# Block-quantised gated feed-forward layer with masked low-rank weight and reordered columns

A Trainium2 kernel in raw Bass, and a series of changes to it. Each change is traced through the code, then its result is given.

The kernel normalises the rows of `x`, adds a product with a masked attention weight to them, and runs a gated feed-forward layer whose weights and activations are rounded to a few levels in blocks of 16. Rows go in 16 tiles of 128. Each tile passes through the stages of `Tile` on the vector engine, `magic` and the plain copies on the scalar engine, and transposes and matmuls on the tensor engine. The last 128 columns skip the rounding and are copied by `kept`, `b_kept` or, for `w_down`, a copy that raises `QD.kept`, and operands are split into a high and a low half for the matmuls. Buffers such as `small`, `ba` and `bq` alternate by parity, the banks of `ps` are shared between phases, and counting semaphores such as `QB.dq`, `a_acc` and `h_red` order all engines.

## The inputs

The reference program's inputs, by name, type and shape:

~~~text
L0_attn_data: float32 [2, 1024, 512]
L0_attn_weight: float32 [512, 512]
L0_attn_mask: int32 [512, 512]
L0_ffn_w_gate: float32 [1376, 512]
L0_ffn_w_up: float32 [1376, 512]
L0_ffn_w_down: float32 [512, 1376]
L0_ffn_mlp_output_scale: float32 [512]
L0_ffn_lr_A: float32 [512, 64]
L0_ffn_lr_B: float32 [64, 512]
L0_ffn_up_reorder_index: int32 [512]
L0_ffn_down_reorder_index: int32 [1376]
~~~

## The kernel

This version passes the check below. Parts that the changes do not touch are left out, as marked.

~~~python
from contextlib import ExitStack
import concourse.bass as bass
from concourse import mybir
F32 = mybir.dt.float32
F16 = mybir.dt.float16
I32 = mybir.dt.int32
U32 = mybir.dt.uint32
ALU = mybir.AluOpType
ACT = mybir.ActivationFunctionType
AX = mybir.AxisListType
RMAX = bass.bass_isa.ReduceOp.max
P = 128
BLOCK = 16
SELECT = 128
MASK_BLOCK = 32
EPS = 1e-5
TOP = 448.0
LEVEL = 6.0
TINY = 1e-12
XS = 256.0
EXPONENT = 0x7F800000
HALF_BIT = 0x00400000
STEP = 2.0 ** 22
FLOOR = 1.5 * STEP
W1_TOP = 1024.0
LOW_CLIP = TINY * LEVEL
HIGH_CLIP = TOP * LEVEL
def blocks(ap):
    return ap.rearrange("p (b j) -> p b j", j=BLOCK)
def positive(n):
    return not isinstance(n, int) or n > 0
def spread(ap, nb):
    return ap.unsqueeze(2).broadcast_to([P, nb, BLOCK])
def ffn_kernel(nc, x, w_attn, mask, w_gate, w_up, w_down, out_scale, lr_a, lr_b, up_index, down_index, out,
               wdt_dram, acc_dram, wt_dram, xt_dram):
    bsz, q_len, D = x.shape
    T = bsz * q_len
    F = w_gate.shape[0]
    R = lr_a.shape[1]
    NT = T // P
    KT = D // P
    FT = -(-F // P)
    FL = F - (FT - 1) * P
    FP = FT * P
    NW = 2 * FT
    QX = D - SELECT
    QH = F - SELECT
    NBX = QX // BLOCK
    NBH = QH // BLOCK
    NBF = F // BLOCK
    CH = [(c, min(512, F - c)) for c in range(0, F, 512)]
    CT = [-(-n // P) for _, n in CH]
    CJ = [2 * sum(CT[:c]) for c in range(3)]
    TILES = [(m, sum(CT[:c]) + f) for c in range(3) for m in range(2) for f in range(CT[c])]
    GROUPS = [(g, min(4, FT - g)) for g in range(0, FT, 4)]
    WG = [(CJ[c] + m * CT[c], CT[c], c) for c in range(3) for m in range(2)]
    NG = 4
    TG = T // NG
    PRODUCTS = [(2 * j + 2, 2 * j + 3) for j in range(5)] + [(12,), (13,), ()]
    SUMS = [(0, 1)] + PRODUCTS[:-1]
    assert NT == 16 and D == 512 and CT == [4, 4, 3] and len(GROUPS) == 3
    x_rows = x.rearrange("a s d -> (a s) d")
    out_rows = out.rearrange("a s d -> (a s) d").rearrange("(t p) d -> t p d", p=P)
    with ExitStack() as ctx:
        def sb(name, shape, dt):
            return ctx.enter_context(nc.sbuf_tensor(name, shape, dt))
        def sem(name):
            return ctx.enter_context(nc.semaphore(name))
        RH = sb("RH", [P, NT * F], F32)
        RW = sb("RW", [P, KT * NW * P], F32)
        RX = sb("RX", [P, NT * D], F32)
        RD = sb("RD", [P, FT * D], F32)
# ... lines 73 to 85 left out
        def scratch(n):
            nonlocal at
            at += n
            return RW[:, at - n:at]
# ... lines 90 to 140 left out
        osn = sb("osn", [P, KT], F32)
        kd = sb("kd", [P, 2, KT], F32)
        sc = sb("sc", [P, 56], F32)
        ps = ctx.enter_context(nc.psum_tensor("ps", [P, 8, 512], F32))
        flat = ps[:, :, :].rearrange("p b n -> p (b n)")
        names = iter(range(56))
        def scalar():
            n = next(names)
            return sc[:, n:n + 1]
        s_xl = [sem(f"x_loaded{g}") for g in range(4)]
        s_ix = sem("down_index_loaded")
        s_up = sem("up_index_loaded")
        s_aw = sem("attention_weights_loaded")
        s_os = sem("out_scale_loaded")
        s_wdl = sem("w_down_loaded")
        s_wl = sem("gate_up_gathered")
        s_pool = sem("pool_step")
        s_dix0 = sem("down_index_cleared")
        s_dc = sem("vector_chain")
        s_amax = [sem(f"amax_ready_{n}") for n in ("x", "w1", "os", "wg", "wu", "wd", "h")]
        s_gmax = [sem(f"gmax_ready_{n}") for n in ("x", "w1", "os", "wg", "wu", "wd", "h")]
        s_var, s_sqrt, s_norm = sem("variance_ready"), sem("sqrt_ready"), sem("norm_scales_ready")
        n_xs, n_mx, n_xT, n_hi, n_lo = (sem(f"norm_{s}") for s in ("rows", "max", "turned", "high", "low"))
        s_ident = sem("half_identity_ready")
        s_xst = [sem(f"x_turned_stored{g}") for g in range(NG)]
        s_xg = [sem(f"x_turned_gathered{g}") for g in range(NG)]
        s_wmax = sem("weight_row_max")
        s_wdm = sem("w_down_max")
        s_wT, s_wTc = sem("gate_up_turned"), sem("gate_up_copied")
        s_wTs = [sem(f"gate_up_stored{c}") for c in range(3)]
        s_wTg = [sem(f"gate_up_turned_gathered{c}") for c in range(3)]
        s_ms, s_mb, s_wm = sem("mask_row_sums"), sem("mask_block_sums"), sem("attn_weight_masked")
        s_wmT, s_at, s_atc = sem("attn_weight_turned"), sem("lr_a_turned"), sem("lr_a_copied")
        s_ab, s_abc = sem("low_rank_product"), sem("low_rank_copied")
        s_w1f, s_w1s = sem("attn_weight_summed"), sem("attn_scale_ready")
        s_w1h, s_w1l = sem("attn_weight_high"), sem("attn_weight_low")
        s_wdT, s_wdc = sem("w_down_turned"), sem("w_down_copied")
# ... lines 178 to 195 left out
        QW, QT, QD, QB = Quant("w"), Quant("x"), Quant("d"), Quant("h")
# ... lines 197 to 201 left out
        block = ctx.enter_context(nc.Block())
        def tile_of(ap, t):
            return ap[:, bass.ds(t, 1), :].rearrange("p a d -> p (a d)")
        def xhalf(t, s):
            return xt[:, :, s, bass.ds(t * P, P)]
        def wqtile(c, j, s):
            return wq[c][:, s, :, bass.ds((j - CJ[c]) * P, P)]
        def four(ap):
            return ap.rearrange("p (k n) -> p k n", n=P)
        wd_bounce = [xs[0], xs[1], spare[2], spare[3]]
        def w_bounce(g):
            j0, n, _ = WG[g]
            a = bounce if g == 0 else RH[:, (NT + WG[g - 1][0]) * D:(NT + WG[g - 1][0] + n) * D]
            return a[:, 0:n * D].rearrange("p (k n) -> p k n", k=KT)
        wd_stores = [len(range(p, FT, 4)) for p in range(4)]
        @block.sync
        def _(sp):
            sp.wait_ge(s_dix0, 1)
            sp.dma_start(dix[:, 0:FT - 1], down_index[0:(FT - 1) * P].rearrange("(f p) -> p f", p=P),
                         allow_slow_non_contiguous=True).then_inc(s_ix, 16)
            sp.dma_start(dix[0:FL, FT - 1:FT], down_index[(FT - 1) * P:F].rearrange("(p f) -> p f", f=1),
                         allow_slow_non_contiguous=True).then_inc(s_ix, 16)
            g = NT // 4
            for n in range(4):
                sp.dma_start(x_raw[:, n * g:(n + 1) * g, :],
                             x_rows[n * g * P:(n + 1) * g * P, :].rearrange("(t p) d -> p t d", p=P)
                             ).then_inc(s_xl[n], 16)
            sp.dma_start(mk.bitcast(I32).rearrange("p (c k) -> p c k", c=KT),
                         mask.rearrange("(c p) k -> p c k", p=P)).then_inc(s_aw, 16)
            sp.dma_start(aw, w_attn.rearrange("(c p) k -> p c k", p=P)).then_inc(s_aw, 16)
            sp.dma_start(lra, lr_a.rearrange("(k p) r -> p k r", p=P)).then_inc(s_aw, 16)
            sp.dma_start(lrb, lr_b).then_inc(s_aw, 16)
            sp.dma_start(uix[:, :], up_index.rearrange("(k p) -> p k", p=P),
# ... lines 235 to 238 left out
            def store_x(g):
                sp.wait_ge(n_lo, (g + 1) * NT // NG)
                for k in range(KT):
                    sp.dma_start(xt_dram[g][k * P:(k + 1) * P, :].rearrange("p (s n) -> p s n", s=2),
                                 xt[:, k, :, g * TG:(g + 1) * TG]).then_inc(s_xst[g], 16)
# ... lines 244 to 259 left out
            def store_acc(t):
                sp.wait_ge(a_acc, t + 1)
                sp.dma_start(acc_dram[bass.ds(t, 1)].rearrange("a p d -> p (a d)"), tile_of(x_raw, t)).then_inc(a_st, 16)
            for f in range(FT):
                n = P if f < FT - 1 else FL
# ... lines 265 to 272 left out
            def load(t, p):
                sp.dma_start(accb[p], acc_dram[bass.ds(t, 1)].rearrange("a p d -> p (a d)")).then_inc(b_ld[p], 16)
            def store(t, p):
                sp.wait_ge(b_out, t + 1)
                sp.dma_start(out_rows[bass.ds(t, 1)].rearrange("a p d -> p (a d)"), outb[p]).then_inc(b_st[p], 16)
# ... lines 278 to 306 left out
            def overall(n, src, dst):
                pool.wait_ge(s_amax[n], 1)
                g.partition_all_reduce(dst, src, P, RMAX).then_inc(s_gmax[n], 1)
            def gather(dst, src, index, done):
                g.indirect_dma_start(
                    out=dst, out_offset=None, in_=src,
                    in_offset=bass.IndirectOffsetOnAxis(ap=index.bitcast(U32), axis=0)).then_inc(done, 16)
            def gather_w(c):
                for k in range(KT):
                    gather(wt[c][:, k, :], wt_dram[c], uix[:, k:k + 1], s_wTg[c])
            def gather_x(n):
                pool.wait_ge(s_xst[n], 16 * KT)
                for k in range(KT):
                    gather(x_turned[n][:, k, :], xt_dram[n], uix[:, k:k + 1], s_xg[n])
# ... lines 321 to 346 left out
            def add(t, p, n):
                pool.wait_ge(b_sc, t + 1)
                pool.wait_ge(b_ld[p], 16 * n)
                g.tensor_tensor(outb[p], outb[p], accb[p], ALU.add).then_inc(b_out, 1)
# ... lines 351 to 353 left out
        def turn(dst, src):
            return nc.tensor.transpose(dst, src, ident[:, :])
        def turn4(dst, src):
            for k in range(KT):
                m = turn(dst[:, k * P:(k + 1) * P], src[:, k * P:(k + 1) * P])
            return m
        def three(dst, lh, ll, rh, rl, first, last):
            nc.tensor.matmul(dst, lh, rh, start=first, stop=False)
            nc.tensor.matmul(dst, lh, rl, start=False, stop=False)
            return nc.tensor.matmul(dst, ll, rh, start=False, stop=last)
        def xcol(t, s, k):
            return xt[:, k, s, bass.ds(t * P, P)]
        @block.tensor
        def _(pe):
            pe.wait_ge(s_pool, 7)
            def norm_T(t, p):
                pe.wait_ge(n_xs, t + 1)
                if positive(t - 1):
                    pe.wait_ge(n_lo, t - 1)
                turn4(ps[:, 5 + p, :], xs[p]).then_inc(n_xT, 1)
# ... lines 374 to 384 left out
            def w_first(j):
                turn4(ps[:, 5 + j % 2, :], w_raw[:, j, :]).then_inc(s_wT, 1)
# ... lines 387 to 420 left out
            def attn(t, p):
                if positive(t - 1):
                    pe.wait_ge(a_acc, t - 1)
                for k in range(KT):
                    m = three(ps[:, 3 + p, :], xcol(t, 0, k), xcol(t, 1, k), w1[:, 0, k, :], w1[:, 1, k, :],
                              k == 0, k == KT - 1)
                m.then_inc(a_mm, 1)
            def w_turn(j, p, bank):
                pe.wait_ge(w_rows, j + 1)
                turn4(ps[:, bank, :], ws[p]).then_inc(QW.P, 1)
            def turn_back(Z, j, src, bank):
                pe.wait_ge(Z.dq, j + 1)
                pe.wait_ge(Z.kept, j + 1)
                if positive(j):
                    pe.wait_ge(Z.lo, j)
                turn4(ps[:, bank, :], src).then_inc(Z.T, 1)
            def x_rows(t, g):
                if positive(t):
                    pe.wait_ge(QT.a, t)
                    pe.wait_ge(QT.kept, t)
                for k in range(KT):
                    for s in range(2):
                        col = bass.ds(s * TG + (t - g * NT // NG) * P, P)
                        m = nc.tensor.matmul(ps[:, 0, k * P:(k + 1) * P], x_turned[g][:, k, col], ident16[:, :],
                                             start=(s == 0), stop=(s == 1))
                m.then_inc(QT.P, 1)
            def gate_up(c, t, p):
                n = CH[c][1]
                u = NT * c + t
                bank = (2, 2, 0)[c] + 2 * p
                if positive(u - 1):
                    pe.wait_ge(h_mul, u - 1)
                if c == 0:
                    pe.wait_ge(QT.lo, t + 1)
                for m in range(2):
                    cols = slice(m * CT[c] * P, m * CT[c] * P + n)
                    for k in range(KT):
                        last = three(ps[:, bank + m, 0:n], xcol(t, 0, k), xcol(t, 1, k),
                                     wq[c][:, 0, k, cols], wq[c][:, 1, k, cols], k == 0, k == KT - 1)
                last.then_inc(h_mm, 1)
            pe.wait_ge(s_w1f, KT)
            pe.wait_ge(s_w1l, 1)
# ... lines 463 to 468 left out
            for j in range(J0):
                for t in PRODUCTS[j][:1]:
                    attn(t, t % 2)
                for f in range(2 * j, min(2 * j + 2, FT)):
                    wd_turn(f)
                pe.wait_ge(QW.kept, min(j + 1, J0 - 1))
                pe.wait_ge(QW.a, min(j + 1, J0 - 1))
                if j + 2 < J0:
                    w_turn(j + 2, j % 2, (0, 7)[j % 2])
                if j + 1 == J0:
                    pe.wait_ge(s_ident, 1)
                    pe.wait_ge(s_xg[0], 16 * KT)
                    x_rows(0, 0)
                    attn(NT - 2, 0)
                turn_back(QW, j, qd[j % 2], 1)
                for t in PRODUCTS[j][1:]:
                    attn(t, t % 2)
            x_rows(1, 0)
            attn(NT - 1, 1)
            pe.wait_ge(QW.lo, J0)
            turn_back(QT, 0, qd[0], 1)
            pe.wait_ge(a_acc, NT)
            pe.wait_ge(s_wdc, FT)
            def pair0(i, g=0, last=False):
                t = 2 * i
                j = i + J0
                if not last:
                    x_rows(t + 2, g)
                turn_back(QT, t + 1, qd[1], 1)
                pe.wait_ge(QW.a, j)
                pe.wait_ge(QW.kept, j)
                w_turn(j, 0, 7)
                gate_up(0, t, 0)
                if not last:
                    x_rows(t + 3, g)
                    turn_back(QT, t + 2, qd[0], 1)
                gate_up(0, t + 1, 1)
                turn_back(QW, j, qd[2], 6)
            pair0(0)
            for g in range(1, NG):
                pe.wait_ge(s_xg[g], 16 * KT)
                with pe.Fori(2 * g - 1, 2 * g + 1) as i:
# ... lines 511 to 513 left out
            def pair1(i, w=True):
                t = 2 * i
                j = i + J1
                if w:
                    pe.wait_ge(QW.a, j)
                    pe.wait_ge(QW.kept, j)
                    w_turn(j, 0, 7)
                gate_up(1, t, 0)
# ... lines 522 to 530 left out
            pe.wait_ge(QW.lo, NW)
            pe.wait_ge(QT.lo, NT)
            def turn_groups(Z, src, t, bank):
                for g, (f0, nf) in enumerate(GROUPS):
                    for f in range(f0, f0 + nf):
                        m = turn(ps[:, bank + g, (f - f0) * P:(f - f0 + 1) * P], src[:, f * P:(f + 1) * P])
                    m.then_inc(Z.T, 1)
            for c in range(KT):
# ... lines 539 to 545 left out
                for q in range(4):
                    gate_up(2, 4 * c + q, q % 2)
                pe.wait_ge(QD.dq, c + 1)
                pe.wait_ge(QD.kept, c + 1)
                turn_groups(QD, bq[0], c, 5)
            def down(t, p):
                pe.wait_ge(QB.lo, 3 * t + 3)
                if positive(t - 1):
                    pe.wait_ge(b_sc, t - 1)
# ... lines 555 to 559 left out
            def b_turn(t, p):
                pe.wait_ge(QB.dq, t + 1)
                pe.wait_ge(QB.kept, t + 1)
                turn_groups(QB, bq[p], t, 2 + 3 * p)
# ... lines 564 to 578 left out
        class Tile:
            def __init__(self, v, Z, t, src, nb, lo, hi, k, a, z, dq, sm, bmax=None):
                self.v, self.Z, self.t, self.src, self.nb = v, Z, t, src, nb
                self.lo, self.hi, self.k, self.a, self.z, self.dq, self.sm = lo, hi, k, a, z, dq, sm
                self.n = nb * BLOCK
                self.bmax = sm[:, 0, 0:nb] if bmax is None else bmax
            def maxima(self):
                self.v.wait_ge(self.Z.P, self.t + 1)
                nc.vector.tensor_reduce(self.bmax, blocks(self.src), AX.X, ALU.max,
                                        apply_absolute_value=True).then_inc(self.Z.bmax, 1)
            def clip(self, wait=True):
                if wait:
                    self.v.wait_ge(self.Z.bmax, self.t + 1)
                nc.vector.tensor_scalar(self.sm[:, 1, 0:self.nb], self.bmax, self.lo, self.hi,
                                        ALU.max, ALU.min).then_inc(self.Z.t, 1)
            def inverse(self):
                self.v.wait_ge(self.Z.t, self.t + 1)
                nc.vector.reciprocal(self.sm[:, 2, 0:self.nb], self.sm[:, 1, 0:self.nb]).then_inc(self.Z.iq, 1)
            def scaled(self):
                self.v.wait_ge(self.Z.iq, self.t + 1)
                parts = self.src if isinstance(self.src, list) else [self.src]
                at = 0
                for s in parts:
                    n = s.shape[-1]
                    b = at // BLOCK
                    m = nc.vector.scalar_tensor_tensor(
                        out=blocks(self.a[:, at:at + n]), in0=blocks(s), scalar=LEVEL,
                        in1=spread(self.sm[:, 2, b:b + n // BLOCK], n // BLOCK), op0=ALU.mult, op1=ALU.mult)
                    at += n
                m.then_inc(self.Z.a, 1)
            def exponent(self):
                self.v.wait_ge(self.Z.a, self.t + 1)
                nc.vector.tensor_scalar(self.z[:, 0:self.n].bitcast(I32), self.a[:, 0:self.n].bitcast(I32),
                                        EXPONENT, HALF_BIT, ALU.bitwise_and, ALU.bitwise_or).then_inc(self.Z.z, 1)
            def shifted(self):
                self.v.wait_ge(self.Z.r, self.t + 1)
                n = self.n
                nc.vector.scalar_tensor_tensor(out=self.a[:, 0:n], in0=self.z[:, 0:n], scalar=FLOOR,
                                               in1=self.a[:, 0:n], op0=ALU.add, op1=ALU.add).then_inc(self.Z.w, 1)
            def level(self):
                self.v.wait_ge(self.Z.w, self.t + 1)
                n = self.n
                nc.vector.scalar_tensor_tensor(out=self.a[:, 0:n], in0=self.z[:, 0:n], scalar=FLOOR,
                                               in1=self.a[:, 0:n], op0=ALU.add, op1=ALU.subtract,
                                               reverse1=True).then_inc(self.Z.q, 1)
            def dequantised(self):
                self.v.wait_ge(self.Z.q, self.t + 1)
                n = self.n
                nc.vector.scalar_tensor_tensor(out=blocks(self.dq[:, 0:n]), in0=blocks(self.a[:, 0:n]), scalar=self.k,
                                               in1=spread(self.sm[:, 1, 0:self.nb], self.nb), op0=ALU.mult,
                                               op1=ALU.mult).then_inc(self.Z.dq, 1)
            def head(self):
                self.maxima()
                self.clip()
                self.inverse()
                self.scaled()
                self.exponent()
            def tail(self):
                self.shifted()
                self.level()
                self.dequantised()
        def magic(act, Z, t, n, z):
            act.wait_ge(Z.z, t + 1)
            nc.scalar.activation(z[:, 0:n], z[:, 0:n], ACT.Relu, bias=nfloor, scale=STEP).then_inc(Z.r, 1)
        @block.vector
        def _(v):
            V = nc.vector
            steps = [0]
            def link(ins):
                steps[0] += 1
                ins.then_inc(s_dc, 1)
                v.wait_ge(s_dc, steps[0])
            V.memset(nfloor, -FLOOR).then_inc(s_norm, 1)
            for t in range(NT):
                if t % (NT // 4) == 0:
                    v.wait_ge(s_xl[t // (NT // 4)], 16)
                last = V.bn_stats(bst[:, t, :], x_raw[:, t, :])
            link(last)
            for t in range(NT):
                last = V.bn_aggr(mv[:, t, :], bst[:, t, :])
            link(last)
            link(V.tensor_scalar(rs[:, 0, :], mv[:, :, 1], EPS, None, ALU.add))
            V.tensor_copy(rs[:, 1, :], rs[:, 0, :]).then_inc(s_var, 1)
            v.wait_ge(s_sqrt, 1)
            link(V.reciprocal(rs[:, 2, :], rs[:, 1, :]))
# ... lines 664 to 669 left out
            def norm_max(t, p):
                v.wait_ge(n_xs, t + 1)
                V.tensor_reduce(amx[:, bass.ds(t, 1)], xs[p], AX.X, ALU.max, apply_absolute_value=True).then_inc(n_mx, 1)
            def norm_low(t, p):
                v.wait_ge(n_hi, t + 1)
                V.scalar_tensor_tensor(out=xhalf(t, 1), in0=four(ps[:, 5 + p, :]), scalar=XS, in1=xhalf(t, 0),
                                       op0=ALU.mult, op1=ALU.subtract).then_inc(n_lo, 1)
# ... lines 677 to 689 left out
            v.wait_ge(n_mx, NT)
            V.tensor_reduce(ax, amx[:, :], AX.X, ALU.max).then_inc(s_amax[0], 1)
            v.wait_ge(s_mb, 1)
            link(V.tensor_scalar(msum[:, 1, :], ps[:, 7, 0:nm], 0.0, None, ALU.is_gt))
# ... lines 694 to 698 left out
            def w_max(j):
                V.tensor_reduce(wmx[:, bass.ds(j, 1)], tile_of(w_raw, j), AX.X, ALU.max,
                                apply_absolute_value=True).then_inc(s_wmax, 1)
# ... lines 702 to 709 left out
            V.tensor_reduce(aw1, w1f.rearrange("p k n -> p (k n)"), AX.X, ALU.max,
                            apply_absolute_value=True).then_inc(s_amax[1], 1)
            v.wait_ge(s_os, 16)
            V.tensor_reduce(aos, osc[:, :], AX.X, ALU.max, apply_absolute_value=True).then_inc(s_amax[2], 1)
            with v.Fori(NW // 2, NW // 2 + 3) as i:
                w_max(i)
# ... lines 716 to 743 left out
            def acc(t, p):
                v.wait_ge(a_mm, t + 1)
                V.scalar_tensor_tensor(out=tile_of(x_raw, t), in0=ps[:, 3 + p, :], scalar=w1s, in1=tile_of(x_raw, t),
                                       op0=ALU.mult, op1=ALU.add).then_inc(a_acc, 1)
# ... lines 748 to 759 left out
            def low2(c, j, bank):
                v.wait_ge(QW.hi, j + 1)
                V.tensor_tensor(wqtile(c, j, 1), four(ps[:, bank, :]), wqtile(c, j, 0), ALU.subtract).then_inc(QW.lo, 1)
            def w_tile(j, b, bank):
                return Tile(v, QW, j, ps[:, bank, 0:QX], NBX, LOW_CLIP, HIGH_CLIP, 1.0 / LEVEL, qa[b], qz[b], qd[b],
                            small[b])
            def x_tile(t, p):
                return Tile(v, QT, t, ps[:, 0, 0:QX], NBX, lox, hix, k6x, qa[p], qz[p], qd[p], small[p])
# ... lines 768 to 804 left out
            def x_low(t):
                v.wait_ge(QT.hi, t + 1)
                V.tensor_tensor(xhalf(t, 1), four(ps[:, 1, :]), xhalf(t, 0), ALU.subtract).then_inc(QT.lo, 1)
            def h_mult(c, t, p):
                n = CH[c][1]
                u = NT * c + t
                v.wait_ge(h_silu, u + 1)
                V.scalar_tensor_tensor(out=tile_of(hc[c], t), in0=ps[:, (3, 3, 1)[c] + 2 * p, 0:n], scalar=xu,
                                       in1=tile_of(hc[c], t), op0=ALU.mult, op1=ALU.mult).then_inc(h_mul, 1)
            def h_max(c, t):
                at, n = CH[c]
                v.wait_ge(h_mul, NT * c + t + 1)
                V.tensor_reduce(hb[:, bass.ds(t, 1), at // BLOCK:(at + n) // BLOCK].rearrange("p a b -> p (a b)"),
                                blocks(tile_of(hc[c], t)), AX.X, ALU.max, apply_absolute_value=True).then_inc(h_red, 1)
            def pair0(i, first=False, last=False):
                t = 2 * i
                j = i + J0
                wtile = w_tile(j, 2, 7)
                new = None if last else x_tile(t + 2, 0)
                if new:
                    new.maxima()
                x_low(t + 1)
                if new:
                    new.clip()
                if not first:
                    low2(1, j - 1, 6)
                if new:
                    new.inverse()
                if not first:
                    h_mult(0, t - 1, 1)
                if new:
                    new.scaled()
                wtile.maxima()
                if new:
                    new.exponent()
                wtile.clip()
                wtile.inverse()
                wtile.scaled()
                if new:
                    new.shifted()
                    new.level()
                wtile.exponent()
                if new:
                    v.wait_ge(QT.T, t + 1)
                    new.dequantised()
                    new = x_tile(t + 3, 1)
                    new.maxima()
                wtile.shifted()
                if new:
                    new.clip()
                wtile.level()
                if new:
                    new.inverse()
                if not first:
                    v.wait_ge(QW.T, j)
                wtile.dequantised()
                if new:
                    new.scaled()
                    x_low(t + 2)
                    new.exponent()
                h_mult(0, t, 0)
                if new:
                    new.shifted()
                    new.level()
                    v.wait_ge(QT.T, t + 2)
                    new.dequantised()
            now, new = x_tile(0, 0), x_tile(1, 1)
            now.shifted()
            acc(NT - 2, 0)
            now.level()
            new.maxima()
            v.wait_ge(QW.T, J0 - 1)
            now.dequantised()
            new.clip()
            low2(0, J0 - 1, 1)
            new.inverse()
            acc(NT - 1, 1)
            new.scaled()
            new.exponent()
            x_low(0)
            new.shifted()
            new.level()
            v.wait_ge(QW.T, J0)
            new.dequantised()
            pair0(0, first=True)
            with v.Fori(1, NT // 2 - 1) as i:
                pair0(i)
            pair0(NT // 2 - 1, last=True)
            h_mult(0, NT - 1, 1)
            low2(1, CJ[2] - 1, 6)
            v.wait_ge(s_gmax[5], 1)
            link(V.tensor_scalar(swd, gwd, 1.0 / top, TINY, ALU.mult, ALU.max))
            link(V.reciprocal(iwd, swd))
            v.wait_ge(s_gmax[2], 1)
# ... lines 899 to 901 left out
            V.tensor_scalar(kd[:, 0, :], osn[:, :], iwd, None, ALU.mult).then_inc(s_dsc, 1)
            V.tensor_scalar(kd[:, 1, :], osn[:, :], iwd, 1.0 / LEVEL, ALU.mult, ALU.mult).then_inc(s_dsc, 1)
            V.tensor_scalar(lod, swd, LOW_CLIP, None, ALU.mult).then_inc(s_dsc, 1)
            V.tensor_scalar(hid, swd, HIGH_CLIP, None, ALU.mult).then_inc(s_dsc, 1)
            V.tensor_tensor(sdo, swd, osm, ALU.mult).then_inc(s_dsc, 1)
            J1 = CJ[2]
            def pair1(i, first=False, w=True):
                t = 2 * i
                j = i + J1
# ... lines 911 to 924 left out
                h_max(1, t)
            v.wait_ge(QT.T, NT)
            pair1(0, first=True)
            with v.Fori(1, NW - J1) as i:
# ... lines 929 to 936 left out
            v.wait_ge(s_dsc, 5)
            def lows(Z, t, bank, dst):
                for g, (f0, nf) in enumerate(GROUPS):
                    v.wait_ge(Z.hi, 3 * t + g + 1)
                    hi, lo = dst(f0, nf)
                    V.tensor_tensor(lo, four(ps[:, bank + g, 0:nf * P]), hi, ALU.subtract).then_inc(Z.lo, 1)
            for c in range(KT):
                d = Tile(v, QD, c, flat[:, 5 * 512:5 * 512 + QH], NBH, lod, hid, kd[:, 1, c:c + 1], ba[0], bz[0], bq[0],
# ... lines 945 to 949 left out
                d.level()
                h_mult(2, 4 * c + 1, 1)
                if c:
                    v.wait_ge(QD.T, 3 * c)
                d.dequantised()
                h_max(2, 4 * c + 1)
                h_mult(2, 4 * c + 2, 0)
                h_max(2, 4 * c + 2)
                h_mult(2, 4 * c + 3, 1)
                lows(QD, c, 5, lambda f0, nf: (wd[:, f0:f0 + nf, c, 0, :], wd[:, f0:f0 + nf, c, 1, :]))
                h_max(2, 4 * c + 3)
            v.wait_ge(h_red, 3 * NT)
            V.tensor_reduce(ah, hb[:, :, :].rearrange("p t b -> p (t b)"), AX.X, ALU.max).then_inc(s_amax[6], 1)
            V.memset(bq[1][:, F:FP], 0.0).then_inc(s_zero, 1)
            v.wait_ge(s_gmax[6], 1)
            link(V.tensor_scalar(sh, gh, 1.0 / top, TINY, ALU.mult, ALU.max))
            link(V.reciprocal(k1h, sh))
            V.tensor_scalar(loh, sh, LOW_CLIP, None, ALU.mult).then_inc(s_hsc, 1)
            V.tensor_scalar(hih, sh, HIGH_CLIP, None, ALU.mult).then_inc(s_hsc, 1)
            V.tensor_scalar(k6h, k1h, 1.0 / LEVEL, None, ALU.mult).then_inc(s_hsc, 1)
            V.tensor_tensor(sdh, sh, sdo, ALU.mult).then_inc(s_hsc, 1)
            v.wait_ge(s_hsc, 4)
            def b_tile(t, p):
                parts = [tile_of(hc[c], t)[:, 0:min(n, QH - at)] for c, (at, n) in enumerate(CH)]
                return Tile(v, QB, t, parts, NBH, loh, hih, k6h, ba[p], bz[p], bq[p], small[p],
                            bmax=hb[:, bass.ds(t, 1), 0:NBH].rearrange("p a b -> p (a b)"))
            def b_low(t, p, g):
                f0, nf = GROUPS[g]
                v.wait_ge(QB.hi, 3 * t + g + 1)
                hi, lo = (four(ht[:, p, s, f0 * P:(f0 + nf) * P]) for s in range(2))
                V.tensor_tensor(lo, four(ps[:, 2 + 3 * p + g, 0:nf * P]), hi, ALU.subtract).then_inc(QB.lo, 1)
            def b_step(t, p, lows=True, last=False):
                now, new = b_tile(t, p), None if last else b_tile(t + 1, 1 - p)
                now.shifted()
                if new:
                    new.clip(wait=False)
                now.level()
                if new:
                    new.inverse()
                if positive(t - 1):
                    v.wait_ge(QB.T, 3 * (t - 1))
                now.dequantised()
                if new:
                    new.scaled()
                    new.exponent()
                if lows:
                    for g in range(3):
                        b_low(t - 1, 1 - p, g)
            first = b_tile(0, 0)
            first.clip(wait=False)
            first.inverse()
            first.scaled()
            first.exponent()
            b_step(0, 0, lows=False)
            b_step(1, 1)
            with v.Fori(1, NT // 2 - 1) as i:
                b_step(2 * i, 0)
                b_step(2 * i + 1, 1)
            b_step(NT - 2, 0)
            b_step(NT - 1, 1, last=True)
            for g in range(3):
                b_low(NT - 1, 1, g)
        @block.scalar
        def _(act):
            A = nc.scalar
# ... lines 1015 to 1022 left out
            def norm_high(t, p):
                act.wait_ge(n_xT, t + 1)
                A.activation(xhalf(t, 0), four(ps[:, 5 + p, :]), ACT.Copy, scale=XS).then_inc(n_hi, 1)
            act.wait_ge(s_norm, 2)
            norm(0, 0)
# ... lines 1028 to 1035 left out
            act.wait_ge(s_at, 1)
            A.activation(lrat, ps[0:R, 4, :], ACT.Copy).then_inc(s_atc, 1)
            def w_copy(g):
                j0, n, _ = WG[g]
                if g:
                    act.wait_ge(s_wmax, j0)
                for q in range(n):
                    act.wait_ge(s_wT, j0 + q + 1)
                    A.activation(w_bounce(g)[:, :, q * P:(q + 1) * P], four(ps[:, 5 + (j0 + q) % 2, :]),
                                 ACT.Copy).then_inc(s_wTc, 1)
            w_copy(0)
            w_copy(1)
            for k in range(KT):
                act.wait_ge(s_ab, k + 1)
                if k == 0:
                    act.wait_ge(s_ms, 1)
                A.activation(ab[:, k, :], ps[:, 5 + k % 2, :], ACT.Copy).then_inc(s_abc, 1)
            w_copy(2)
            w_copy(3)
            act.wait_ge(s_w1s, 1)
            A.activation(w1[:, 0, :, :].rearrange("p k n -> p (k n)"), w1f.rearrange("p k n -> p (k n)"),
                         ACT.Copy, scale=w1g).then_inc(s_w1h, 1)
            w_copy(4)
            w_copy(5)
            def wd_copy(f):
                n = P if f < FT - 1 else FL
                act.wait_ge(s_wdT, f + 1)
                if f >= 4:
                    act.wait_ge(s_wds[f % 4], 16 * (f // 4))
                A.activation(wd_bounce[f % 4][0:n, :], ps[0:n, 5 + f % 2, :], ACT.Copy).then_inc(s_wdc, 1)
            act.wait_ge(s_wsc, 6)
            def rows(c, j, p, single=False):
                if positive(j - 1):
                    act.wait_ge(QW.P, j if single else j - 1)
                A.activation(four(ws[p]), wt[c][:, :, bass.ds((j - CJ[c]) * P, P)], ACT.Copy,
                             scale=winv[:, bass.ds(j, 1)]).then_inc(w_rows, 1)
            def high2(c, j, bank):
                act.wait_ge(QW.T, j + 1)
                A.activation(wqtile(c, j, 0), four(ps[:, bank, :]), ACT.Copy).then_inc(QW.hi, 1)
            def kept(Z, t, dst, bank, scale, free, n):
                act.wait_ge(Z.a, t + 1)
                if positive(n):
                    act.wait_ge(free, n)
                A.activation(dst[:, QX:D], ps[:, bank, QX:D], ACT.Copy, scale=scale).then_inc(Z.kept, 1)
            J0 = CJ[1]
            def x_kept(t, p):
                first = isinstance(t, int) and t < 2
                kept(QT, t, qd[p], 0, k1x, QW.T if first else QT.T, J0 - 1 + t if first else t - 1)
# ... lines 1084 to 1089 left out
            act.wait_ge(s_xsc, 6)
            act.wait_ge(s_w1l, 1)
            for j in range(J0):
                if j + 2 < J0:
                    rows(0, j + 2, j % 2)
                if j >= 1:
                    high2(0, j - 1, 1)
                if j + 1 < J0:
                    p = 1 - j % 2
                    kept(QW, j + 1, qd[p], (0, 7)[p], 1.0, QW.T, j)
                    magic(act, QW, j + 1, QX, qz[p])
                else:
                    x_kept(0, 0)
                    magic(act, QT, 0, QX, qz[0])
                for f in range(2 * j, min(2 * j + 2, FT)):
                    wd_copy(f)
            act.wait_ge(s_wTg[1], 16 * KT)
            rows(1, J0, 0, single=True)
            high2(0, J0 - 1, 1)
            def x_high(t):
                act.wait_ge(QT.T, t + 1)
                A.activation(xhalf(t, 0), four(ps[:, 1, :]), ACT.Copy).then_inc(QT.hi, 1)
            def silu(c, t, p):
                n = CH[c][1]
                act.wait_ge(h_mm, NT * c + t + 1)
                A.activation(tile_of(hc[c], t), ps[:, (2, 2, 0)[c] + 2 * p, 0:n], ACT.Silu, scale=xg).then_inc(h_silu, 1)
            x_kept(1, 1)
            magic(act, QT, 1, QX, qz[1])
            x_high(0)
            for p in range(4):
                act.wait_ge(s_wds[p], 16 * wd_stores[p])
            act.wait_ge(a_st, 16 * NT)
            def w_kept(j, dst):
                kept(QW, j, dst, 7, 1.0, QW.T, j)
            def pair0(i, first=False, last=False):
                t = 2 * i
                j = i + J0
                if not first:
                    silu(0, t - 1, 1)
                x_high(t + 1)
                if not first:
                    high2(1, j - 1, 6)
                if not last:
                    x_kept(t + 2, 0)
                    magic(act, QT, t + 2, QX, qz[0])
                w_kept(j, qd[2])
                magic(act, QW, j, QX, qz[2])
                if last:
                    act.wait_ge(s_wTg[2], 16 * KT)
                rows(2 if last else 1, j + 1, 0, single=True)
                silu(0, t, 0)
                if not last:
                    x_high(t + 2)
                    x_kept(t + 3, 1)
                    magic(act, QT, t + 3, QX, qz[1])
# ... lines 1145 to 1150 left out
            J1 = CJ[2]
            def pair1(i, first=False, w=True, more=True):
                t = 2 * i
                j = i + J1
# ... lines 1155 to 1163 left out
                silu(1, t, 0)
            act.wait_ge(QT.T, NT)
            pair1(0, first=True)
            with act.Fori(1, NW - J1 - 1) as i:
# ... lines 1168 to 1174 left out
            for c in range(KT):
# ... lines 1176 to 1178 left out
                A.activation(bq[0][:, QH:F], flat[:, 5 * 512 + QH:5 * 512 + F], ACT.Copy,
                             scale=kd[:, 0, c:c + 1]).then_inc(QD.kept, 1)
                magic(act, QD, c, QH, bz[0])
                for q in range(4):
                    silu(2, 4 * c + q, q % 2)
                for g, (f0, nf) in enumerate(GROUPS):
                    act.wait_ge(QD.T, 3 * c + g + 1)
                    A.activation(wd[:, f0:f0 + nf, c, 0, :], four(ps[:, 5 + g, 0:nf * P]), ACT.Copy).then_inc(QD.hi, 1)
            act.wait_ge(s_hsc, 4)
            act.wait_ge(s_zero, 2)
            def b_kept(t, p):
                if positive(t - 1):
                    act.wait_ge(QB.T, 3 * (t - 1))
                at, n = CH[2]
                A.activation(bq[p][:, QH:F], tile_of(hc[2], t)[:, QH - at:n], ACT.Copy, scale=k1h).then_inc(QB.kept, 1)
            def b_highs(t, p):
                if positive(t - 1):
                    act.wait_ge(b_mm, t - 1)
                for g, (f0, nf) in enumerate(GROUPS):
                    act.wait_ge(QB.T, 3 * t + g + 1)
                    A.activation(four(ht[:, p, 0, f0 * P:(f0 + nf) * P]), four(ps[:, 2 + 3 * p + g, 0:nf * P]),
                                 ACT.Copy).then_inc(QB.hi, 1)
            def result(t, p, n):
                act.wait_ge(b_mm, t + 1)
                if positive(n):
                    act.wait_ge(b_st[p], 16 * n)
                A.activation(outb[p], ps[:, p, :], ACT.Copy, scale=sdh).then_inc(b_sc, 1)
            b_kept(0, 0)
            magic(act, QB, 0, QH, bz[0])
            def b_step(t, p, last=False):
                if not last:
                    b_kept(t + 1, 1 - p)
                    magic(act, QB, t + 1, QH, bz[1 - p])
                b_highs(t, p)
# ... lines 1213 to 1229 left out
_INS = ['L0_attn_data', 'L0_attn_weight', 'L0_attn_mask', 'L0_ffn_w_gate', 'L0_ffn_w_up', 'L0_ffn_w_down',
        'L0_ffn_mlp_output_scale', 'L0_ffn_lr_A', 'L0_ffn_lr_B', 'L0_ffn_up_reorder_index',
        'L0_ffn_down_reorder_index']
def kernel(**inputs):
# ... lines 1234 to 1239 left out
    for name in _INS:
        a = _np.ascontiguousarray(inputs[name])
        arrays[f"in_{name}_dram"] = a
        args.append(nc.dram_tensor(f"in_{name}_dram", a.shape, _mybir.dt.from_np(a.dtype), kind="ExternalInput").ap())
# ... lines 1244 to 1246 left out
    args.append(nc.dram_tensor("out_0_dram", shape, _mybir.dt.float32, kind="ExternalOutput").ap())
    args.append(nc.dram_tensor("w_down_turned_dram", (hidden, width), _mybir.dt.float32, kind="Internal").ap())
    args.append(nc.dram_tensor("acc_dram", (tiles, 128, width), _mybir.dt.float32, kind="Internal").ap())
    args.append([nc.dram_tensor(f"gate_up_turned{c}_dram", (width, 2 * (-(-n // 128)) * 128), _mybir.dt.float32,
                                kind="Internal").ap() for c, n in enumerate((512, 512, hidden - 1024))])
    args.append([nc.dram_tensor(f"x_turned{g}_dram", (width, 2 * tiles * 128 // 4), _mybir.dt.float16,
# ... lines 1253 to 1257 left out
~~~

## The check

Each version is built for the chip and then run in the instruction-level simulator with its race detector on. The run must end, and the outputs must be finite and agree with the reference within bounds. A version can fail by a data race (a PSUM bank conflict among them), a semaphore race, a deadlock, NaN or inf, wrong values, a read of memory that it has not written, or a refusal by the build. The simulator fills memory that was never written with NaN and refuses most reads of bytes that still belong to an earlier tile.

## Change 1, to the kernel above

~~~diff
--- before.py
+++ after.py
@@ -992,15 +992,22 @@
                 if new:
                     new.scaled()
                     new.exponent()
-                if lows:
-                    for g in range(3):
-                        b_low(t - 1, 1 - p, g)
+                for g in range(3):
+                    b_low(t - 1, 1 - p, g)
             first = b_tile(0, 0)
             first.clip(wait=False)
             first.inverse()
             first.scaled()
             first.exponent()
-            b_step(0, 0, lows=False)
+            second = b_tile(1, 1)
+            second.clip(wait=False)
+            second.inverse()
+            second.scaled()
+            first.shifted()
+            first.level()
+            second.exponent()
+            first.dequantised()
+            v.wait_ge(QB.dq, 1)
             b_step(1, 1)
             with v.Fori(1, NT // 2 - 1) as i:
                 b_step(2 * i, 0)
~~~

The change replaces `b_step(0, 0, lows=False)` with code that interleaves the stages of tiles 0 and 1, adds `v.wait_ge(QB.dq, 1)` before `b_step(1, 1)`, and makes the `b_low` calls unconditional. Two things are to be checked: whether the waits on the `QB` semaphores in the new order can all be met alongside `magic` and `b_kept`, and whether `first.dequantised()` has read `small[0]` before tile 2's `clip` overwrites it.

`first.exponent()` raises `QB.z` to 1, and `magic(act, QB, 0, QH, bz[0])` answers with `QB.r` 1, for which `first.shifted()` waits. The three `second` stages before it wait only on counts 2 of `QB.t` and `QB.iq`, raised by their own predecessors. `second.exponent()` makes `QB.z` 2; after `b_kept(1, 1)`, which waits on no `QB` count, `magic` gives `QB.r` 2 to `now.shifted()` in `b_step(1, 1)`. `b_highs(0, 0)` follows and needs `QB.T`, which `b_turn` raises after `QB.dq` 1 and `QB.kept` 1. Both precede `b_low(0, 0, g)`. Every wait has its increment ahead of it, and the remaining `b_step` calls all had `lows` true.

`first.dequantised()` reads row 1 of `small[0]`. In `b_step(1, 1)`, `new` is tile 2 on `small[0]`, and `new.clip(wait=False)` writes that row. `QB.r` 2 stems from `second.exponent()`, issued before `first.dequantised()`, so it does not cover the read. `v.wait_ge(QB.dq, 1)` does, because the only increment that can meet it comes from `first.dequantised()` on completion.

Verdict: it passes the check.

Result: the version passed the check.

## Change 2, on top of change 1

~~~diff
--- before.py
+++ after.py
@@ -56,7 +56,7 @@
     WG = [(CJ[c] + m * CT[c], CT[c], c) for c in range(3) for m in range(2)]
     NG = 4
     TG = T // NG
-    PRODUCTS = [(2 * j + 2, 2 * j + 3) for j in range(5)] + [(12,), (13,), ()]
+    PRODUCTS = [(2 * j + 2, 2 * j + 3) for j in range(4)] + [(10,), (11,), (12,), ()]
     SUMS = [(0, 1)] + PRODUCTS[:-1]
     assert NT == 16 and D == 512 and CT == [4, 4, 3] and len(GROUPS) == 3
     x_rows = x.rearrange("a s d -> (a s) d")
@@ -147,7 +147,7 @@
         def scalar():
             n = next(names)
             return sc[:, n:n + 1]
-        s_xl = [sem(f"x_loaded{g}") for g in range(4)]
+        s_xl = [sem(f"x_loaded{g}") for g in range(8)]
         s_ix = sem("down_index_loaded")
         s_up = sem("up_index_loaded")
         s_aw = sem("attention_weights_loaded")
@@ -165,7 +165,7 @@
         s_xst = [sem(f"x_turned_stored{g}") for g in range(NG)]
         s_xg = [sem(f"x_turned_gathered{g}") for g in range(NG)]
         s_wmax = sem("weight_row_max")
-        s_wdm = sem("w_down_max")
+        s_wdm, s_hpart = sem("w_down_max"), sem("h_max_parts")
         s_wT, s_wTc = sem("gate_up_turned"), sem("gate_up_copied")
         s_wTs = [sem(f"gate_up_stored{c}") for c in range(3)]
         s_wTg = [sem(f"gate_up_turned_gathered{c}") for c in range(3)]
@@ -221,8 +221,8 @@
                          allow_slow_non_contiguous=True).then_inc(s_ix, 16)
             sp.dma_start(dix[0:FL, FT - 1:FT], down_index[(FT - 1) * P:F].rearrange("(p f) -> p f", f=1),
                          allow_slow_non_contiguous=True).then_inc(s_ix, 16)
-            g = NT // 4
-            for n in range(4):
+            g = NT // len(s_xl)
+            for n in range(len(s_xl)):
                 sp.dma_start(x_raw[:, n * g:(n + 1) * g, :],
                              x_rows[n * g * P:(n + 1) * g * P, :].rearrange("(t p) d -> p t d", p=P)
                              ).then_inc(s_xl[n], 16)
@@ -479,15 +479,15 @@
                     pe.wait_ge(s_ident, 1)
                     pe.wait_ge(s_xg[0], 16 * KT)
                     x_rows(0, 0)
-                    attn(NT - 2, 0)
+                    attn(NT - 3, 1)
                 turn_back(QW, j, qd[j % 2], 1)
                 for t in PRODUCTS[j][1:]:
                     attn(t, t % 2)
             x_rows(1, 0)
-            attn(NT - 1, 1)
+            attn(NT - 2, 0)
             pe.wait_ge(QW.lo, J0)
             turn_back(QT, 0, qd[0], 1)
-            pe.wait_ge(a_acc, NT)
+            attn(NT - 1, 1)
             pe.wait_ge(s_wdc, FT)
             def pair0(i, g=0, last=False):
                 t = 2 * i
@@ -498,6 +498,8 @@
                 pe.wait_ge(QW.a, j)
                 pe.wait_ge(QW.kept, j)
                 w_turn(j, 0, 7)
+                if not positive(i):
+                    pe.wait_ge(a_acc, NT)
                 gate_up(0, t, 0)
                 if not last:
                     x_rows(t + 3, g)
@@ -650,8 +652,8 @@
                 v.wait_ge(s_dc, steps[0])
             V.memset(nfloor, -FLOOR).then_inc(s_norm, 1)
             for t in range(NT):
-                if t % (NT // 4) == 0:
-                    v.wait_ge(s_xl[t // (NT // 4)], 16)
+                if t % 2 == 0:
+                    v.wait_ge(s_xl[t // 2], 16)
                 last = V.bn_stats(bst[:, t, :], x_raw[:, t, :])
             link(last)
             for t in range(NT):
@@ -870,7 +872,7 @@
                     new.dequantised()
             now, new = x_tile(0, 0), x_tile(1, 1)
             now.shifted()
-            acc(NT - 2, 0)
+            acc(NT - 3, 1)
             now.level()
             new.maxima()
             v.wait_ge(QW.T, J0 - 1)
@@ -878,14 +880,15 @@
             new.clip()
             low2(0, J0 - 1, 1)
             new.inverse()
-            acc(NT - 1, 1)
             new.scaled()
             new.exponent()
+            acc(NT - 2, 0)
             x_low(0)
             new.shifted()
             new.level()
             v.wait_ge(QW.T, J0)
             new.dequantised()
+            acc(NT - 1, 1)
             pair0(0, first=True)
             with v.Fori(1, NT // 2 - 1) as i:
                 pair0(i)
@@ -956,10 +959,18 @@
                 h_mult(2, 4 * c + 2, 0)
                 h_max(2, 4 * c + 2)
                 h_mult(2, 4 * c + 3, 1)
+                if c == 0:
+                    v.wait_ge(h_red, 2 * NT)
+                    V.tensor_reduce(amx[:, 0:1], hb[:, :, 0:CH[2][0] // BLOCK], AX.XY, ALU.max).then_inc(s_hpart, 1)
+                if c == KT - 1:
+                    h_max(2, NT - 1)
+                    v.wait_ge(h_red, 3 * NT)
+                    V.tensor_reduce(amx[:, 1:2], hb[:, :, CH[2][0] // BLOCK:NBF], AX.XY, ALU.max).then_inc(s_hpart, 1)
+                    v.wait_ge(s_hpart, 2)
+                    V.tensor_reduce(ah, amx[:, 0:2], AX.X, ALU.max).then_inc(s_amax[6], 1)
                 lows(QD, c, 5, lambda f0, nf: (wd[:, f0:f0 + nf, c, 0, :], wd[:, f0:f0 + nf, c, 1, :]))
-                h_max(2, 4 * c + 3)
-            v.wait_ge(h_red, 3 * NT)
-            V.tensor_reduce(ah, hb[:, :, :].rearrange("p t b -> p (t b)"), AX.X, ALU.max).then_inc(s_amax[6], 1)
+                if c < KT - 1:
+                    h_max(2, 4 * c + 3)
             V.memset(bq[1][:, F:FP], 0.0).then_inc(s_zero, 1)
             v.wait_ge(s_gmax[6], 1)
             link(V.tensor_scalar(sh, gh, 1.0 / top, TINY, ALU.mult, ALU.max))
@@ -978,7 +989,7 @@
                 v.wait_ge(QB.hi, 3 * t + g + 1)
                 hi, lo = (four(ht[:, p, s, f0 * P:(f0 + nf) * P]) for s in range(2))
                 V.tensor_tensor(lo, four(ps[:, 2 + 3 * p + g, 0:nf * P]), hi, ALU.subtract).then_inc(QB.lo, 1)
-            def b_step(t, p, lows=True, last=False):
+            def b_step(t, p, last=False):
                 now, new = b_tile(t, p), None if last else b_tile(t + 1, 1 - p)
                 now.shifted()
                 if new:
@@ -1007,7 +1018,6 @@
             first.level()
             second.exponent()
             first.dequantised()
-            v.wait_ge(QB.dq, 1)
             b_step(1, 1)
             with v.Fori(1, NT // 2 - 1) as i:
                 b_step(2 * i, 0)
~~~

The change splits the `x` load over eight semaphores, moves the last `attn` and `acc` steps later, takes the maximum of `hb` in two parts, and drops `v.wait_ge(QB.dq, 1)`. Two things are to be checked: whether `acc` has read banks 3 and 4 of `ps` before `gate_up` overwrites them, and whether tile 0's `dequantised` has read `small[0]` before tile 2's `clip` writes it.

`attn` fills bank `3 + p` and `acc` reads it. `SUMS` now names tiles 0 to 12, and `acc(NT - 3, 1)`, `acc(NT - 2, 0)` and `acc(NT - 1, 1)` bring `a_acc` to 16. In `pair0(0)`, `positive(i)` is false, so the tensor engine waits for that 16 before `gate_up(0, t, 0)` takes banks 2 and 3 and the next call takes 4 and 5. Both banks have been read.

`first.dequantised()` reads row 1 of `small[0]`; in `b_step(1, 1)`, `new.clip(wait=False)` of tile 2 writes it. Between them `now.shifted()` waits for `QB.r` 2. That count comes from `magic` after `QB.z` 2, raised by `second.exponent()`, which is issued before `first.dequantised()`. The wait therefore proves completion only through `second.exponent()`.

`QB.dq` is awaited by `b_turn` on the tensor engine, and the wait on `QB.w` 2 in `now.level()` comes after the clip. No wait orders the read before the write, a data race. The Trainium skill's PSUM page gives VectorE a strict FIFO, and `now.shifted()` runs between the two, but the detector asks for a wait that covers the read.

Verdict: it fails with a data race.

Result: the version failed with a data race.

~~~text
RaceCondition: Single-core race (core 0)
WRITE(small0) without proper synchronization with prior op READ(small0) which is DVE instruction #676, but this WRITE is only synchronized with DVE instructions through #675.
Prior Instruction I-4515 : DVE TensorScalarPtr wait:S[h_level]>=1 out=[dt.float32@RW_set+2816:[[11264, 128], [1, 1248]]] in=[dt.float32@RW_set:[[11264, 128], [1, 1248]], dt.float32@sc_set+28:[[56, 128], [1, 1]], dt.float32@small0_set+78:[[234, 128], [1, 78], [0, 16]]] op0=AluOpType.mult reverse0=False op1=AluOpType.mult reverse1=False apply_transpose=False is_tensor_scalar_addr=False is_scalar_tensor_tensor=True is_tensor_tensor_scan=False negate_second_output=False  update:S[h_dequantised]++1
[cut]
~~~

## Change 3, to the kernel above

~~~diff
--- before.py
+++ after.py
@@ -1096,7 +1096,7 @@
                     high2(0, j - 1, 1)
                 if j + 1 < J0:
                     p = 1 - j % 2
-                    kept(QW, j + 1, qd[p], (0, 7)[p], 1.0, QW.T, j)
+                    kept(QW, j + 1, qd[p], (0, 7)[p], LEVEL, QW.T, j)
                     magic(act, QW, j + 1, QX, qz[p])
                 else:
                     x_kept(0, 0)
@@ -1108,7 +1108,7 @@
             high2(0, J0 - 1, 1)
             def x_high(t):
                 act.wait_ge(QT.T, t + 1)
-                A.activation(xhalf(t, 0), four(ps[:, 1, :]), ACT.Copy).then_inc(QT.hi, 1)
+                A.activation(xhalf(t, 0), four(ps[:, 1, :]), ACT.Copy, scale=k6x).then_inc(QT.hi, 1)
             def silu(c, t, p):
                 n = CH[c][1]
                 act.wait_ge(h_mm, NT * c + t + 1)
@@ -1120,7 +1120,7 @@
                 act.wait_ge(s_wds[p], 16 * wd_stores[p])
             act.wait_ge(a_st, 16 * NT)
             def w_kept(j, dst):
-                kept(QW, j, dst, 7, 1.0, QW.T, j)
+                kept(QW, j, dst, 7, LEVEL, QW.T, j)
             def pair0(i, first=False, last=False):
                 t = 2 * i
                 j = i + J0
@@ -1190,14 +1190,14 @@
                 if positive(t - 1):
                     act.wait_ge(QB.T, 3 * (t - 1))
                 at, n = CH[2]
-                A.activation(bq[p][:, QH:F], tile_of(hc[2], t)[:, QH - at:n], ACT.Copy, scale=k1h).then_inc(QB.kept, 1)
+                A.activation(bq[p][:, QH:F], tile_of(hc[2], t)[:, QH - at:n], ACT.Copy, scale=LEVEL).then_inc(QB.kept, 1)
             def b_highs(t, p):
                 if positive(t - 1):
                     act.wait_ge(b_mm, t - 1)
                 for g, (f0, nf) in enumerate(GROUPS):
                     act.wait_ge(QB.T, 3 * t + g + 1)
                     A.activation(four(ht[:, p, 0, f0 * P:(f0 + nf) * P]), four(ps[:, 2 + 3 * p + g, 0:nf * P]),
-                                 ACT.Copy).then_inc(QB.hi, 1)
+                                 ACT.Copy, scale=k6h).then_inc(QB.hi, 1)
             def result(t, p, n):
                 act.wait_ge(b_mm, t + 1)
                 if positive(n):
~~~

The change sets the scale of the `QW` copies in `kept` from tile 1 on and of the copy in `b_kept` to `LEVEL`, and gives `x_high` and `b_highs` the scales `k6x` and `k6h`. Two things are to be checked: whether the `dequantised` and kept columns of each tile carry one common scale, applied once, and whether `x_low` and `b_low` subtract each high half from a value at its own scale.

`scaled` forms `LEVEL` times the source over the clipped maximum, and `dequantised` multiplies by `self.k` and that maximum. `w_tile` passes `1.0 / LEVEL`, so columns 0 to 383 return at scale 1. From tile 1 on, `kept` copies columns 384 to 511 of the same bank, now times `LEVEL`. `turn_back` turns both parts together and `gate_up` sums over all 512 columns, so 128 of them weigh six times too much. In `b_tile`, `k6h` is `k1h` over `LEVEL`, so its rounded columns carry `k1h`, while the 128 from `b_kept` now carry 6. `result` multiplies both by `sdh`, whose factor `sh` undoes `k1h` but not the 6. Neither tile has one common scale.

`x_high` stores `k6x` times `ps[:, 1, :]`, and `x_low` subtracts that from the unscaled bank; `b_highs` and `b_low` do the same with `k6h`. The halves still add up to the bank, up to the rounding of the low half, but the low half is no longer a small remainder, and `three` omits low times low. This second fault costs precision. The factor of six enters earlier, in the weight tiles, and reaches every output row.

Verdict: it gives wrong values.

Result: the version gave wrong values.

~~~text
output 0 (2, 1024, 512): relative error 9.096e-01 (under 2e-2 is asked for); farthest at (1, 74, 500): 11.040847778320312 for 1.1655559539794922
~~~
